# A change to a kernel

A Trainium2 kernel in Tile. Each change is traced through the code before it is run; then its result is given, and at the end why.

## The kernel

This version passes the check below. Parts that the changes do not touch are left out, as marked.

~~~python
import math
from contextlib import ExitStack
import concourse.bass as bass
import concourse.tile as tile
from concourse import mybir
from concourse.bass import ts
from concourse.masks import make_identity
from concourse._compat import with_exitstack
F32 = mybir.dt.float32
AF = mybir.ActivationFunctionType
ALU = mybir.AluOpType
AX = mybir.AxisListType
PSUM = bass.MemoryType.PSUM
DRAM = bass.MemoryType.DRAM
P = 128
LR = 0.001
EPS = 1e-5
TOP_K = 2
N_SHARED = 1
@with_exitstack
def kernel_body(
    ctx: ExitStack,
# ... lines 23 to 31 left out
    w_router_t: bass.AP,
    e_w1t: bass.AP,
    e_b1: bass.AP,
    e_w2t: bass.AP,
    e_b2: bass.AP,
    s_w1t: bass.AP,
# ... lines 38 to 43 left out
):
    nc = tc.nc
    B, S, D = x.shape
    NE = e_b2.shape[0]
    NFC = e_w1t.shape[2] // P
    NX = NE + 1
    NCH = S // P
    NT = B * NCH
    BLK = 4
    NBLK = NT // BLK
    BT = BLK * P
    NTOK = NT * P
    NTL = TOP_K * NTOK // P + NE - 1
    HW = D + 16
    WIN = 32
    ADV = 7
    AHD = ADV
    R = WIN * B
    Q = ADV * B
    C = R + AHD * B
    NR = S * B
    GL = 32
    TOL = 2.0 ** -15
    ALPHA = LR * 2.0 / (B * D)
    SCALE = 1.0 / math.sqrt(N_SHARED + TOP_K / NE)
    const = ctx.enter_context(tc.tile_pool(name="const", bufs=1))
    wpool = ctx.enter_context(tc.tile_pool(name="wpool", bufs=1))
    big = ctx.enter_context(tc.tile_pool(name="big", bufs=1))
    hpool = ctx.enter_context(tc.tile_pool(name="hpool", bufs=1))
    front = ExitStack()
    front.enter_context(tc.manual_schedule())
    ct_sb = const.tile([P, B], F32, name="ct_sb")
    nc.sync.dma_start(ct_sb, c_t)
    wmod_sb = const.tile([P, 6, D], F32, name="wmod_sb")
    nc.scalar.dma_start(wmod_sb, wmod.rearrange("p (m d) -> p m d", d=D))
    x_sb = big.tile([P, NT, D], F32, name="x_sb")
    half = NCH // BLK
    order = [b * half + i for i in range(half) for b in range(B)]
    def tok(ap, j):
        b, i = j // half, j % half
        return ap[b, i * BT:(i + 1) * BT, :].rearrange("(c p) d -> p c d", p=P)
    for j in order:
        nc.sync.dma_start(x_sb[:, ts(j, BLK), :], tok(x, j))
    wkv_sb = const.tile([P, 2 * D], F32, name="wkv_sb")
    nc.scalar.dma_start(wkv_sb, w_kv)
    wq_sb = const.tile([P, D], F32, name="wq_sb")
    nc.scalar.dma_start(wq_sb, w_q)
    a_bufs = [wpool.tile([P, D], F32, name=f"a{i}") for i in range(2)]
    c_bufs = [wpool.tile([P, D], F32, name=f"c{i}") for i in range(2)]
    u_bufs = [wpool.tile([P, D + 2], F32, name=f"u{i}") for i in range(2)]
    v_bufs = [wpool.tile([P, D + 1], F32, name=f"v{i}") for i in range(2)]
    def load_params(wa, wc, u, v, queue):
        queue.dma_start(wa, w1)
        queue.dma_start(u[:, D:D + 1], b1.rearrange("(p o) -> p o", o=1))
        queue.dma_start(wc, w2)
        queue.dma_start(v[:, 0:D], w2t)
        queue.dma_start(v[:, D:D + 1], b2.rearrange("(p o) -> p o", o=1))
    def half_bias(u):
        nc.vector.tensor_scalar(u[:, D + 1:D + 2], u[:, D:D + 1], 0.5, None, ALU.mult)
    def other(bufs, w):
        return bufs[0] if w is bufs[1] else bufs[1]
    load_params(a_bufs[0], c_bufs[0], u_bufs[0], v_bufs[0], nc.scalar)
    iw = const.tile([P, P + NE], F32, name="iw")
    ident, wr_sb = iw[:, 0:P], iw[:, P:P + NE]
    make_identity(nc, ident)
    halves = const.tile([P, 3], F32, name="halves")
# ... lines 110 to 112 left out
    ones = const.tile([P, P], F32, name="ones")
    nc.vector.memset(ones, 1.0)
    minus = const.tile([P, 1], F32, name="minus")
    nc.vector.memset(minus, -ALPHA)
    desc = const.tile([P, 1, NE], F32, name="desc")
    for e in range(NE):
        nc.vector.memset(desc[:, :, e:e + 1], float(NE - e))
    before = const.tile([P, WIN + ADV, B], F32, name="before")
    sw1 = const.tile([P, NFC * P], F32, name="sw1")
    sw2 = const.tile([P, NFC, D], F32, name="sw2")
    eb1 = const.tile([P, NX, NFC], F32, name="eb1")
    eb2 = const.tile([P, BLK, D], F32, name="eb2")
    I32 = mybir.dt.int32
    def iota(name, shape, pattern, base=0, mult=0):
        i = const.tile([P, *shape], I32, name=name + "_i")
        nc.gpsimd.iota(i, pattern=pattern, base=base, channel_multiplier=mult)
        f = const.tile([P, *shape], F32, name=name)
        nc.gpsimd.tensor_copy(f, i)
        return f
    tri = const.tile([P, P], F32, name="tri")
    ends = [const.tile([P, NE // 2 + NE], F32, name=f"ends{i}") for i in range(2)]
    eb1r = const.tile([P, P], F32, name="eb1r")
    wqT = const.tile([P, D], F32, name="wqT")
    ad_bufs = [const.tile([P, D + 1], F32, name=f"ad{i}") for i in range(2)]
    hm_bufs = [const.tile([P, R], F32, name=f"hm{i}") for i in range(2)]
    dl_bufs = [const.tile([P, D], F32, name=f"dl{i}") for i in range(2)]
    el_bufs = [const.tile([P, D], F32, name=f"el{i}") for i in range(2)]
    sums = const.tile([P, 3, 2, Q], F32, name="sums")
# ... lines 141 to 184 left out
    mod = const.tile([P, 6, B], F32, name="mod")
    gb_rep = const.tile([P, B, D], F32, name="gb_rep")
    mv = const.tile([P, NT], F32, name="mv")
    rstd = const.tile([P, NT], F32, name="rstd")
    def ln_stats(pool, j):
        st = pool.tile([P, BLK, 2, 3], F32, name="st")
# ... lines 191 to 195 left out
        both = pool.tile([P, BLK, 2], F32, name="both")
        half_ = pool.tile([P, BLK], F32, name="half_")
        var = pool.tile([P, BLK], F32, name="var")
# ... lines 199 to 205 left out
        g.tensor_tensor(
            rstd[:, c], var, halves[:, 2:3].to_broadcast([P, BLK]), ALU.pow
        )
    def ln_scaled(pool, j):
        xh = pool.tile([P, BLK, D], F32, name="xh")
        for i in range(BLK):
            c = j * BLK + i
            nc.vector.tensor_scalar(
                xh[:, i, :], x_sb[:, c, :], mv[:, c:c + 1], rstd[:, c:c + 1],
                ALU.subtract, ALU.mult,
            )
        return xh
    def ln_turned(pt, xh, j, shift, scale, dst):
        b = j // half
        for i in range(BLK):
            nc.tensor.transpose(pt[:, ts(i, P)], xh[:, i, :], ident)
        nc.scalar.activation(
            dst, pt, AF.Identity, bias=mod[:, shift, b:b + 1], scale=mod[:, scale, b:b + 1]
        )
    hT = hpool.tile([P, NBLK, BT], F32, name="hT")
    ffd = ctx.enter_context(tc.tile_pool(name="ffd", bufs=1, space=DRAM))
    h_sort = ffd.tile([NE * NTOK + P, HW], F32, name="h_sort")
    y_tab = ffd.tile([TOP_K * NTOK, D], F32, name="y_tab")
    e_all = ffd.tile([P, NE, 2 * NFC * P], F32, name="e_all")
    with tc.tile_pool(name="scanbig", bufs=1) as sbig, tc.tile_pool(
        name="kdram", bufs=1, space=DRAM
    ) as kdp, tc.tile_pool(name="s_sb", bufs=2) as sp_:
        kT = sbig.tile([P, S, B], F32, name="kT")
        vT = sbig.tile([P, S, B], F32, name="vT")
        k_dram = kdp.tile([(S + 2 * ADV) * B, D], F32, name="k_dram")
        k_tok = k_dram[0:S * B, :].rearrange("(s b) d -> b s d", b=B)
        g_dram = kdp.tile([NR, NR], F32, name="g_dram")
        kc = kT.rearrange("p s b -> p (s b)")
        vc = vT.rearrange("p s b -> p (s b)")
        PAIR = 2 * ADV - 1
        SHIFT = next(i for i in range(PAIR) if (S + WIN + i) % PAIR in (0, ADV - 1))
        def end(i):
            return (i + 1) * (ADV - 1) + (i + 1) // 2 - SHIFT
        def span(i):
            return min(max(0, end(i) - WIN), S), min(end(i), S)
        NI = next(i for i in range(S) if span(i)[0] == S)
        GI = next(i for i in range(NI) if span(i)[0])
        LG = NI - GI + 1
        PF = 6
        assert end(0) > 0 and span(NI - 1)[1] == S and end(NI) - WIN == S
        def group(g):
            o = span(GI + g - 1)[0]
            return o, span(GI + g)[0] - o
        def load_keys(c, queue):
            t, g0, g1 = k_rows[c % 2], c * GL, min((c + 1) * GL, LG)
# ... lines 256 to 267 left out
        def leaving(i):
            return k_rows[(i - GI) // GL % 2][:, (i - GI) % GL, :]
        def load_products(i, queue):
            (op, pe), (o, e) = span(i - 1), span(i)
            gm = sp_.tile([P, R], F32, name="gm", bufs=PF + 1)
            queue.dma_start(
                gm[0:(pe - op) * B, 0:(e - o) * B], g_dram[op * B:pe * B, o * B:e * B]
            )
            return gm
        k_rows = [sbig.tile([P, GL, D + 2], F32, name=f"k_row{i}") for i in range(2)]
        for i, eng in enumerate((nc.gpsimd, nc.vector)):
            eng.memset(k_rows[i], 0.0)
        FILL = 8
        blank = sbig.tile([P, FILL, HW], F32, name="blank")
        def fill(n):
            r0, r1 = n * P * FILL, min((n + 1) * P * FILL, NE * NTOK + P)
            nr = (r1 - r0) // P
            nc.sync.dma_start(
                h_sort[r0:r1, :].rearrange("(p r) d -> p r d", r=nr), blank[:, 0:nr, :]
            )
        def together(n):
            e, k = n // 2, n % 2
            nc.sync.dma_start(
                e_all[:, e, k * NFC * P:(k + 1) * NFC * P],
                e_w2t[:, e, :, :].rearrange("p c d -> p (c d)") if k else e_w1t[:, e, :],
            )
        early_work = [(together, n) for n in range(2 * NE)] + [
            (fill, n) for n in range(-(-(NE * NTOK + P) // (P * FILL)))
        ]
        ap_ = front.enter_context(tc.tile_pool(name="a_sb", bufs=2))
        aps = front.enter_context(tc.tile_pool(name="a_ps", bufs=2, space=PSUM))
        def bank(name, tag, shape, bufs=2):
            return aps.tile([P, *shape], F32, name=name, tag=tag, bufs=bufs)
        sc = ap_.tile([P, B], F32, name="sc", bufs=1)
        nc.scalar.activation(sc, minus.to_broadcast([P, B]), AF.Silu)
        nc.scalar.activation(sc, ct_sb, AF.Silu)
        for m0, m1 in ((0, 2), (2, 6)):
            pm = bank("pm", "r", [6, B])
            for m in range(m0, m1):
                nc.tensor.matmul(pm[:, m, :], lhsT=wmod_sb[:, m, :], rhs=sc, start=True, stop=True)
            if m0 == 0:
                ln_stats(ap_, order[0])
            else:
                ln_stats(ap_, order[1])
            nc.vector.tensor_copy(mod[:, m0:m1, :], pm[:, m0:m1, :])
            for m in (1, 4):
                if m0 <= m < m1:
                    nc.vector.tensor_scalar_add(mod[:, m, :], mod[:, m, :], 1.0)
        xhs = {}
        def project(j):
            b, s0 = j // half, (j % half) * BT
            for n in range(2):
                pk = bank("pk", "k", [BT], 4)
# ... lines 321 to 330 left out
            kr = ap_.tile([P, BLK, D], F32, name="kr")
            nc.vector.tensor_copy(kr, pr)
            nc.sync.dma_start(tok(k_tok, j), kr)
        GW = Q + R + P
        gw_bufs = [sp_.tile([P, P + GW], F32, name=f"gw{i}", bufs=1) for i in range(4)]
        flat = before.rearrange("p s b -> p (s b)")
        def multiply(r, pg):
            c0, c1 = r * P, min(r * P + GW, NR)
            nc.tensor.matmul(
                pg[:, 0:c1 - c0], lhsT=kc[:, c0:c0 + P], rhs=kc[:, c0:c1],
                start=True, stop=True,
            )
# ... lines 343 to 357 left out
        def gates():
            sgn = ap_.tile([P, 2, B], F32, name="sgn", bufs=1)
            mag = ap_.tile([P, 2, B], F32, name="mag", bufs=1)
            for i, m in enumerate((2, 5)):
                g, x_, y_ = mod[:, m, :], sgn[:, i, :], mag[:, i, :]
                nc.vector.tensor_scalar(x_, g, 0.0, 2.0, ALU.is_ge, ALU.mult)
                nc.vector.tensor_scalar(y_, g, -1.0, None, ALU.mult)
                nc.vector.tensor_tensor(y_, y_, g, ALU.max)
                nc.vector.tensor_scalar(
                    y_, y_, 0.25, SCALE if m == 5 else 1.0, ALU.max, ALU.mult
                )
                nc.vector.scalar_tensor_tensor(g, x_, -1.0, y_, ALU.add, ALU.mult)
        def gb_rows():
            pg = bank("pg", "t", [B, D])
            for b in range(B):
                dg = ap_.tile([P, P], F32, name="dg")
# ... lines 374 to 420 left out
        before = flat
# ... lines 422 to 424 left out
        with tc.tile_pool(name="s_ps", bufs=1, space=PSUM) as sps, tc.manual_schedule():
            def base(i, wa, alone):
                o, e = span(i)
                n = (min(e + AHD, S) - o) * B
                z = sps.tile([P, C + P], F32, name="z")
                nc.tensor.matmul(
                    z[:, 0:n], lhsT=wa, rhs=kc[:, o * B:o * B + n], start=True, stop=alone
                )
                return z
            def values(i, v):
                o, e = span(i)
                n = (e - o) * B
                vb = sp_.tile([P, R], F32, name="vb")
                nc.scalar.activation(
                    vb[:, 0:n], vc[:, o * B:o * B + n], AF.Identity, bias=v[:, D:D + 1],
                    scale=-1.0,
                )
                return vb
            def leave_u(i, dl):
                pu = sps.tile([P, 2 * D + 2], F32, name="pu")
                nc.tensor.matmul(
                    pu[:, 0:D + 2], lhsT=dl, rhs=leaving(i), start=True, stop=True
                )
                return pu
            def leave_v(ad, el):
                pv = sps.tile([P, 2 * D + 2], F32, name="pv")
                nc.tensor.matmul(pv[:, 0:D + 1], lhsT=el, rhs=ad, start=True, stop=True)
                return pv
            def update(bufs, w, p):
                new, n = other(bufs, w), w.shape[1]
                nc.vector.scalar_tensor_tensor(new, p[:, 0:n], -ALPHA, w, ALU.mult, ALU.add)
                return new
            def turn(p, w):
                nc.tensor.transpose(p[:, D + 2:2 * D + 2], w[:, 0:D], ident)
            def turned(bufs, w, p):
                new = other(bufs, w)
                nc.scalar.copy(new, p[:, D + 2:2 * D + 2])
                return new
            def add_changes(cur, old, n, m):
                sq = sp_.tile([P, 2, 2 * Q], F32, name="sq")
                va = sp_.tile([P, 2, Q], F32, name="va")
                ch = sp_.tile([P, 2, 2 * Q], F32, name="ch")
# ... lines 467 to 476 left out
            pt = sps.tile([P, 2 * D + 2], F32, name="pu")
# ... lines 478 to 483 left out
            for i in range(NI):
# ... lines 485 to 490 left out
                y = sps.tile([P, R + P], F32, name="y")
                da = sps.tile([P, D], F32, name="da")
                if prev:
                    ae_p, ad_p, er_p, dz_p, q_p = prev
                    nc.tensor.matmul(
                        z[:, 0:rn], lhsT=dz_p[0:ro, :], rhs=gms.pop(i)[0:ro, 0:rn],
                        start=False, stop=True,
                    )
                    nm = sp_.tile([P, R], F32, name="nm")
# ... lines 500 to 514 left out
                    )
                if i + PF < NI and i:
                    gms[i + PF] = load_products(i + PF, nc.sync)
                if early_work and i >= 9 and i % 3 == 0:
                    do, n = early_work.pop(0)
                    do(n)
                more = todo.pop(0) if todo else None
                if more is not None:
                    pk = sps.tile([P, GW], F32, name="pk")
# ... lines 524 to 528 left out
                ae = sp_.tile([P, 2, C], F32, name="ae", bufs=4)
                at, et = ae[:, 0, :], ae[:, 1, :]
                nc.scalar.activation(at[:, 0:rc], z[:, 0:rc], AF.Silu, bias=u[:, D:D + 1])
                th = sp_.tile([P, R], F32, name="th")
                nc.scalar.activation(
                    th[:, 0:rn], z[:, 0:rn], AF.Tanh, bias=u[:, D + 1:D + 2], scale=0.5
                )
                if more is not None:
                    masked(more, pk)
                mT = sp_.tile([P, R], F32, name="mT")
# ... lines 539 to 541 left out
                nc.tensor.matmul(
                    y[:, 0:rn], lhsT=wc, rhs=at[:, 0:rn], start=not prev, stop=True
                )
                ta = z[:, C:C + P]
# ... lines 546 to 548 left out
                if not last:
                    pg = sps.tile([P, 2, R], F32, name="pg")
# ... lines 551 to 557 left out
                tm = sps.tile([P, P], F32, name="tm")
# ... lines 559 to 568 left out
                dr = sp_.tile([P, D], F32, name="dr")
# ... lines 570 to 576 left out
                er = sp_.tile([P, D], F32, name="er")
                nc.scalar.copy(er[0:rn, :], y[0:rn, R:R + P])
                dz = sp_.tile([P, D], F32, name="dz")
# ... lines 580 to 588 left out
                if q:
                    turn(pv, v_new)
                    wc = turned(c_bufs, wc, pv)
                    u, v = u_new, v_new
                more = todo.pop(0) if todo else None
                if more is not None:
                    pk = sps.tile([P, GW], F32, name="pk")
                    multiply(more, pk)
                    masked(more, pk)
                if qn:
                    dl, el = dl_bufs[i % 2], el_bufs[i % 2]
                    nc.gpsimd.tensor_copy(dl[0:qn, :], dz[0:qn, :])
                    nc.gpsimd.tensor_copy(el[0:qn, :], er[0:qn, :])
                    if prev:
                        m = (span(i + 2)[0] - on) * B if i + 1 < NI else 0
                        add_changes(
                            ae[:, :, 0:qn + m], ae_p[:, :, q:q + qn + m], qn, m
                        )
                prev = (ae, ad, er, dz, q)
                c = (i - GI) // GL + 1
                if (i - GI) % GL == 1 and 1 < c and c * GL < LG:
                    load_keys(c, nc.sync)
            pu, pv = leave_u(NI, dl), leave_v(ad, el)
            u, v = update(u_bufs, u, pu), update(v_bufs, v, pv)
            turn(pu, u)
            turn(pv, v)
            wa, wc = turned(a_bufs, wa, pu), turned(c_bufs, wc, pv)
        assert not early_work
        flag = const.tile([1, 1], mybir.dt.int32, name="flag")
        with tc.tile_pool(name="f_sb", bufs=1) as fp, tc.tile_pool(
            name="f_ps", bufs=1, space=PSUM
        ) as fps:
            worst = fp.tile([P, 6], F32, name="worst")
            nc.vector.tensor_reduce(
                worst, sums.rearrange("p k v q -> p (k v) q"), AX.X, ALU.max
            )
            pf = fps.tile([1, 6, P], F32, name="pf")
            for k in range(6):
                nc.tensor.transpose(pf[:, k, :], worst[:, k:k + 1], ident)
            top = fp.tile([1, 6], F32, name="top")
            nc.vector.tensor_reduce(top, pf, AX.X, ALU.max)
            was, now, val = top[:, 2:4], top[:, 0:2], top[:, 4:6]
            ratio = fp.tile([1, 2], F32, name="ratio")
# ... lines 632 to 634 left out
            rest = fp.tile([1, 2], F32, name="rest")
            nc.vector.tensor_tensor(rest, now, ratio, ALU.mult)
            ok = fp.tile([1, 4], F32, name="ok")
# ... lines 638 to 643 left out
            nc.vector.tensor_scalar(flag, ok[:, 0:1], -1.0, 1.0, ALU.mult, ALU.add)
        again = nc.values_load(flag[0:1, 0:1], min_val=0, max_val=1)
        with tc.If(again > 0):
            load_params(wa, wc, u, v, nc.scalar)
            half_bias(u)
            with tc.tile_pool(name="o_sb", bufs=1) as op_, tc.tile_pool(
                name="o_ps", bufs=1, space=PSUM
            ) as ops:
                with tc.For_i(0, S, 1) as t:
                    kt = op_.tile([P, B], F32, name="kt")
                    nc.vector.tensor_copy(kt, kT[:, bass.ds(t, 1), :].rearrange("p s b -> p (s b)"))
                    vt = op_.tile([P, B], F32, name="vt")
                    nc.vector.tensor_copy(vt, vT[:, bass.ds(t, 1), :].rearrange("p s b -> p (s b)"))
                    pz = ops.tile([P, B], F32, name="pz1")
                    nc.tensor.matmul(pz, lhsT=wa, rhs=kt, start=True, stop=True)
                    a1 = op_.tile([P, B], F32, name="a1")
                    nc.scalar.activation(a1, pz, AF.Silu, bias=u[:, D:D + 1])
                    t1 = op_.tile([P, B], F32, name="t1")
                    nc.scalar.activation(t1, pz, AF.Tanh, bias=u[:, D + 1:D + 2], scale=0.5)
                    m1 = op_.tile([P, B], F32, name="m1")
                    nc.vector.scalar_tensor_tensor(m1, a1, 1.0, t1, ALU.subtract, ALU.mult)
                    d1 = op_.tile([P, B], F32, name="d1")
                    nc.vector.scalar_tensor_tensor(d1, a1, 1.0, m1, ALU.add, ALU.subtract)
                    py = ops.tile([P, B], F32, name="py1")
                    nc.tensor.matmul(py, lhsT=wc, rhs=a1, start=True, stop=True)
                    e1 = op_.tile([P, B], F32, name="e1")
# ... lines 670 to 672 left out
                    pt1 = ops.tile([B, 4, D], F32, name="pt1")
                    for k, src in enumerate((kt, a1, d1, e1)):
                        nc.tensor.transpose(pt1[:, k, :], src, ident)
                    r1 = op_.tile([B, 4, D + 1], F32, name="r1")
                    nc.vector.memset(r1, 1.0)
                    nc.vector.tensor_copy(r1[:, :, 0:D], pt1)
                    pd = ops.tile([B, D], F32, name="pd")
                    nc.tensor.matmul(pd, lhsT=e1, rhs=v[:, 0:D], start=True, stop=True)
                    z1 = op_.tile([B, D], F32, name="z1")
                    nc.vector.scalar_tensor_tensor(z1, pd, 0.5, r1[:, 2, 0:D], ALU.mult, ALU.mult)
                    pu1 = ops.tile([P, D + 2], F32, name="pu1")
# ... lines 684 to 687 left out
                    pv1 = ops.tile([P, 2 * D + 1], F32, name="pv1")
# ... lines 689 to 695 left out
                    for w, p in (
                        (wa, pu1[:, 0:D]), (u[:, D:D + 2], pu1[:, D:D + 2]),
                        (wc, pv1[:, 0:D]), (v, pv1[:, D:2 * D + 1]),
                    ):
                        nc.vector.scalar_tensor_tensor(w, p, -ALPHA, w, ALU.mult, ALU.add)
    ffn = ctx.enter_context(tc.tile_pool(name="ffn", bufs=1))
    with ExitStack() as stage, tc.tile_pool(
        name="e_pa", bufs=3, space=PSUM
    ) as pa, tc.tile_pool(name="e_py", bufs=2, space=PSUM) as epy, tc.tile_pool(
        name="e_pt", bufs=2, space=PSUM
    ) as ept, tc.tile_pool(name="e_pl", bufs=1, space=PSUM) as epl, tc.manual_schedule():
        def small(name, shape, dtype=F32):
            return ffn.tile([P, *shape], dtype, name=name)
        def bank(pool, name, tag, shape):
            return pool.tile([P, *shape], F32, name=name, tag=tag)
        def over_e(v_, n=BLK):
            return v_.unsqueeze(2).to_broadcast([P, n, NE])
        best = small("best", [TOP_K, NT])
        gate = small("gate", [TOP_K, NT])
        hs_all = [small(f"hs_all{j}", [NFC, BT]) for j in range(NBLK)]
        gT = small("gT", [NBLK, P])
        gpad = small("gpad", [NT, P // BLK])
        pl = small("pl", [NT, NE])
        taken = [small(f"taken{j}", [BLK, NE]) for j in range(NBLK)]
        carry = [small(f"carry{j}", [BLK, NE]) for j in range(NBLK + 1)]
        nc.vector.tensor_scalar(
            carry[0], region.unsqueeze(1).to_broadcast([P, BLK, NE]), 1.0 / P, None, ALU.mult
        )
        b2g = small("b2g", [B])
        nc.vector.tensor_tensor(
            b2g, v[:, D:D + 1].to_broadcast([P, B]), mod[:, 2, :], ALU.mult
        )
        pqw = bank(pa, "pqw", "a", [D])
        nc.tensor.matmul(pqw, lhsT=wqT, rhs=wa, start=True, stop=True)
        wqa = small("wqa", [D])
        nc.scalar.copy(wqa, pqw)
        nc.gpsimd.memset(gpad, 0.0)
        nc.gpsimd.memset(gpad[:, :, NE:NX], 1.0)
        qp = ExitStack()
        ep = qp.enter_context(tc.tile_pool(name="q_sb", bufs=2))
        HR = 5
        hrs = [ep.tile([P, BLK, TOP_K, HW], F32, name=f"hr{i}", bufs=1) for i in range(HR)]
        def ids(j, copy):
            copy(
                hrs[j % HR][:, :, :, D:HW],
                rowid[:, ts(j, BLK), :].unsqueeze(3).to_broadcast([P, BLK, TOP_K, HW - D]),
            )
        for j in range(HR):
            ids(j, nc.gpsimd.tensor_copy)
        aq, yq, pyts, mean, hits, ranks = {}, {}, {}, {}, {}, {}
        def mlp_a(j):
            pz = bank(pa, "pz", "a", [BT])
            nc.tensor.matmul(pz, lhsT=wqa, rhs=hT[:, j, :], start=True, stop=True)
            aq[j] = ep.tile([P, BT], F32, name="aq", bufs=6)
            nc.scalar.activation(aq[j], pz, AF.Silu, bias=u[:, D:D + 1])
        def mlp_b(j):
            b = j // half
            py = bank(epy, "pq", "y", [BT])
            nc.tensor.matmul(py, lhsT=wc, rhs=aq.pop(j), start=True, stop=True)
            yq[j] = ep.tile([P, BT], F32, name="yq")
            nc.scalar.activation(
                yq[j], py, AF.Identity, bias=b2g[:, b:b + 1], scale=mod[:, 2, b:b + 1]
            )
        def residual(j):
            pyts[j] = bank(ept, "pyt", "t", [BLK, D])
            y = yq.pop(j)
            for i in range(BLK):
                nc.tensor.transpose(pyts[j][:, i, :], y[:, ts(i, P)], ident)
        def added(j):
            xs = x_sb[:, ts(j, BLK), :]
            nc.vector.tensor_tensor(xs, pyts.pop(j), xs, ALU.add)
        def stats(j):
            st = ep.tile([P, BLK, 6], F32, name="st6")
            ag = ep.tile([P, BLK, 2], F32, name="ag")
            for i in range(BLK):
                nc.vector.bn_stats(st[:, i, :], x_sb[:, j * BLK + i, :])
            for i in range(BLK):
                nc.vector.bn_aggr(ag[:, i, :], st[:, i, :])
            var = ep.tile([P, BLK], F32, name="varq")
            nc.vector.tensor_scalar(var, ag[:, :, 1], EPS, None, ALU.add)
            r = [ep.tile([P, BLK], F32, name=f"r{i}") for i in range(2)]
            bits = ep.tile([P, BLK], I32, name="bits")
            nc.vector.tensor_single_scalar(bits, var.bitcast(I32), 1, ALU.arith_shift_right)
            nc.vector.tensor_scalar(
                r[0].bitcast(I32), bits, -1.0, float(0x5f3759df), ALU.mult, ALU.add
            )
            t = ep.tile([P, BLK], F32, name="tq")
            at = 0
            for _ in range(3):
                nc.vector.tensor_tensor(t, r[at], r[at], ALU.mult)
                nc.vector.scalar_tensor_tensor(t, t, -0.5, var, ALU.mult, ALU.mult)
                nc.vector.scalar_tensor_tensor(r[1 - at], t, 1.5, r[at], ALU.add, ALU.mult)
                at = 1 - at
            nm = ep.tile([P, BLK], F32, name="nmq")
            nc.vector.scalar_tensor_tensor(nm, ag[:, :, 0], -1.0, r[at], ALU.mult, ALU.mult)
            mean[j] = (nm, r[at])
        def turned_rows(j):
            nm, r = mean.pop(j)
            xh = ep.tile([P, BLK, D], F32, name="xh")
            for i in range(BLK):
                nc.scalar.activation(
                    xh[:, i, :], x_sb[:, j * BLK + i, :], AF.Identity, bias=nm[:, i:i + 1],
                    scale=r[:, i:i + 1],
                )
            ln_turned(bank(ept, "pt", "t", [BT]), xh, j, 3, 4, hT[:, j, :])
        def rows(j):
            if j >= HR:
                ids(j, nc.scalar.copy)
            ptrs = []
            for i in range(0, BLK, 2):
                ptr = bank(pa, "ptr", "a", [2, P + NE])
                for k in range(2):
                    nc.tensor.matmul(
                        ptr[:, k, :], lhsT=hT[:, j, ts(i + k, P)], rhs=iw,
                        start=True, stop=True,
                    )
                c = j * BLK + i
                nc.scalar.copy(pl[:, c:c + 2, :], ptr[:, :, P:P + NE])
                ptrs.append(ptr)
            for i in range(0, BLK, 2):
                nc.scalar.copy(
                    hrs[j % HR][:, i:i + 2, :, 0:D],
                    ptrs[i // 2][:, :, 0:P].unsqueeze(2).to_broadcast([P, 2, TOP_K, D]),
                )
        def choose(j):
            c = ts(j, BLK)
            hits[j] = ep.tile([P, TOP_K, BLK, NE], F32, name="hits")
            rest = pl[:, c, :]
            first = ep.tile([P, BLK], F32, name="first")
            for k in range(TOP_K):
# ... lines 826 to 831 left out
                if k + 1 < TOP_K:
                    left = ep.tile([P, BLK, NE], F32, name="left")
# ... lines 834 to 840 left out
        def rank(j):
            rk = bank(epl, "rk", "l", [BLK, NE])
            nc.tensor.matmul(rk, lhsT=tri, rhs=taken[j], start=True, stop=False)
            for d in range(1, BLK):
                nc.tensor.matmul(
                    rk[:, d:BLK, :], lhsT=ones, rhs=taken[j][:, 0:BLK - d, :],
                    start=False, stop=False,
                )
            nc.tensor.matmul(rk, lhsT=ones, rhs=carry[j], start=False, stop=True)
            ranks[j] = rk
        def count(j):
            own = ep.tile([P, NE], F32, name="own")
            nc.vector.tensor_reduce(
                own, taken[j].rearrange("p c e -> p e c"), AX.X, ALU.add
            )
            nc.vector.tensor_tensor(
                carry[j + 1], carry[j], own.unsqueeze(1).to_broadcast([P, BLK, NE]), ALU.add
            )
        def send(j):
            at = ep.tile([P, TOP_K, BLK, NE], F32, name="at")
# ... lines 861 to 864 left out
            place = ep.tile([P, TOP_K, BLK], F32, name="place")
            nc.vector.tensor_reduce(place, at, AX.X, ALU.add)
            place_i = ep.tile([P, TOP_K, BLK], I32, name="place_i", bufs=HR)
            nc.vector.tensor_copy(place_i, place)
            for i in range(BLK):
                for k in range(TOP_K):
                    w = nc.gpsimd.indirect_dma_start(
                        out=h_sort[:, :], out_offset=bass.IndirectOffsetOnAxis(
                            ap=place_i[:, k, i:i + 1], axis=0
                        ),
                        in_=hrs[j % HR][:, i, k, :], in_offset=None,
                        bounds_check=NE * NTOK - 1, oob_is_err=False,
                    )
                    tc.declare_no_dep(w.ins, group="places", reason="places are disjoint")
                    tc.add_to_no_dep_group("places", w.ins)
        ups = [(j, f) for j in range(NBLK) for f in range(NFC)]
        def shared_up(n):
            for _ in range(n):
                if ups:
                    j, f = ups.pop(0)
                    ph = bank(pa, "ph", "a", [BT])
                    nc.tensor.matmul(
                        ph, lhsT=sw1[:, ts(f, P)], rhs=hT[:, j, :], start=True, stop=True
                    )
                    nc.scalar.activation(
                        hs_all[j][:, f, :], ph, AF.Gelu_apprx_tanh, bias=eb1[:, NE, f:f + 1]
                    )
        for j in range(4):
            mlp_a(j)
            if j == 1:
                mlp_b(0)
            if j == 2:
                residual(0)
                added(0)
                mlp_b(1)
        stats(0)
        residual(1)
        added(1)
        turned_rows(0)
        mlp_b(2)
        rows(0)
        stats(1)
        residual(2)
        for j in range(4, NBLK):
            mlp_a(j)
        for j in range(NBLK):
            choose(j)
# ... lines 912 to 914 left out
            if j + 3 < NBLK:
                mlp_b(j + 3)
            if j >= 1:
                shared_up(2)
            if j + 1 < NBLK:
                rows(j + 1)
            if j + 2 < NBLK:
                added(j + 2)
            send(j)
            count(j)
            if j + 2 < NBLK:
                stats(j + 2)
            if j + 3 < NBLK:
                residual(j + 3)
            if j >= 1:
                shared_up(3)
        prob, two, sm = small("prob", [NT, NE]), small("two", [NT]), small("sm", [NT])
        nc.vector.tensor_tensor(prob, pl, over_e(best[:, 0, :], NT), ALU.subtract)
        nc.vector.tensor_tensor(two, best[:, 1, :], best[:, 0, :], ALU.subtract)
        nc.scalar.activation(prob, prob, AF.Exp)
        nc.scalar.activation(two, two, AF.Exp)
        pp = bank(epl, "pp", "l", [NE])
        nc.tensor.matmul(pp, lhsT=ones, rhs=carry[NBLK][:, 0, :], start=True, stop=True)
        cnt = small("cnt", [NE])
        nc.vector.tensor_tensor(cnt, pp, region, ALU.subtract)
        over = small("over", [NE, NT])
        nc.vector.tensor_tensor(
            over, cnt.unsqueeze(2).to_broadcast([P, NE, NT]),
            edge.unsqueeze(1).to_broadcast([P, NE, NT]), ALU.is_gt,
        )
        tiles = small("tiles", [NE])
        nc.vector.tensor_reduce(tiles, over, AX.X, ALU.add)
        nc.vector.tensor_reduce(sm, prob, AX.X, ALU.add)
        nc.vector.reciprocal(gate[:, 0, :], sm)
        nc.vector.tensor_tensor(prob, prob, over_e(gate[:, 0, :], NT), ALU.mult)
        for j in range(NBLK):
            nc.vector.tensor_tensor(
                gpad[:, ts(j, BLK), 0:NE], prob[:, ts(j, BLK), :], taken[j], ALU.mult
            )
        nc.vector.tensor_tensor(gate[:, 1, :], two, gate[:, 0, :], ALU.mult)
        for h in range(2):
            pg = bank(ept, "pg", "t", [NBLK // 2, P])
            for i in range(NBLK // 2):
                j = h * (NBLK // 2) + i
                nc.tensor.transpose(
                    pg[:, i, :], gpad[:, ts(j, BLK), :].rearrange("p c e -> p (c e)"), ident
                )
            nc.scalar.copy(gT[:, h * (NBLK // 2):(h + 1) * (NBLK // 2), :], pg)
        h0 = NE // 2
        nc.vector.tensor_copy(ends[0][:, h0:h0 + NE], tiles)
        at, d = 0, 1
# ... lines 966 to 985 left out
        nc.vector.scalar_tensor_tensor(
            head, gone, float(NTOK // P), head, ALU.mult, ALU.add
        )
        which = small("which", [NTL, 2], I32)
        nc.vector.tensor_scalar(
            which[:, :, 1], head, float(P), float(NE * NTOK), ALU.mult, ALU.min
        )
        whose = small("whose", [NTL])
        nc.vector.tensor_scalar(whose, gone, float(NE - 1), None, ALU.min)
        nc.vector.tensor_copy(which[:, :, 0], whose)
        code = small("code", [NTL, NFC])
        nc.vector.scalar_tensor_tensor(
            code, whose.unsqueeze(2).to_broadcast([P, NTL, NFC]), float(NFC),
            lane[:, 0:NFC].unsqueeze(1).to_broadcast([P, NTL, NFC]), ALU.mult, ALU.add,
        )
        nc.vector.tensor_scalar(code, code, part, None, ALU.is_equal)
        pb = bank(epl, "pb", "l", [NTL, NFC])
        nc.tensor.matmul(
            pb.rearrange("p t f -> p (t f)"), lhsT=eb1r,
            rhs=code.rearrange("p t f -> p (t f)"), start=True, stop=True,
        )
        b1t = small("b1t", [NTL, NFC])
        nc.vector.tensor_copy(b1t, pb)
        qp.close()
        ep = stage.enter_context(tc.tile_pool(name="e_sb", bufs=2))
        def shared_down(c):
            j, i = c // BLK, c % BLK
            py = bank(epy, "ps", "y", [D])
            nc.tensor.matmul(py, lhsT=gT[:, j, :], rhs=eb2[:, i, :], start=True, stop=False)
            for f in range(NFC):
                nc.tensor.matmul(
                    py, lhsT=hs_all[j][:, f, ts(i, P)], rhs=sw2[:, f, :],
                    start=False, stop=(f == NFC - 1),
                )
            sh = ep.tile([P, D], F32, name="sh")
            nc.vector.tensor_tensor(sh, py, gb_rep[:, j // half, :], ALU.mult)
            nc.vector.tensor_tensor(x_sb[:, c, :], x_sb[:, c, :], sh, ALU.add)
        def values(t):
            return [
                nc.sync.value_load(which[0:1, t, i:i + 1], min_val=0, max_val=m)
                for i, m in enumerate((NE - 1, NE * NTOK))
            ]
        def weights(e):
            wt = ep.tile([P, 2, NFC, P], F32, name="wt", bufs=5)
            nc.sync.dma_start(
                wt.rearrange("p k f d -> p (k f d)"),
                e_all[:, bass.ds(e, 1), :].rearrange("p e f -> p (e f)"),
            )
            return wt
        def tokens(at):
            xg = ep.tile([P, HW], F32, name="xg", bufs=6)
            nc.sync.dma_start(xg, h_sort[bass.ds(at, P), :])
            return xg
        def turn_in(xg):
            pt = bank(ept, "pt2", "t", [P])
            nc.tensor.transpose(pt, xg[:, 0:D], ident)
            xT = ep.tile([P, P], F32, name="xT", bufs=3)
            nc.vector.tensor_copy(xT, pt)
            to = ep.tile([P, 1], I32, name="to", bufs=6)
            nc.vector.tensor_copy(to, xg[:, D:D + 1])
            return xT, to
        def up(t, xT, wt):
            ph = bank(pa, "ph2", "a", [NFC, P])
            hs = ep.tile([P, NFC, P], F32, name="hs2", bufs=3)
            for f in range(NFC):
                nc.tensor.matmul(
                    ph[:, f, :], lhsT=wt[:, 0, f, :], rhs=xT, start=True, stop=True
                )
            for f in range(NFC):
                nc.scalar.activation(
                    hs[:, f, :], ph[:, f, :], AF.Gelu_apprx_tanh, bias=b1t[:, t, f:f + 1]
                )
            return hs
        def down(hs, wt, to):
            py = bank(epy, "py2", "y", [P])
            for f in range(NFC):
                nc.tensor.matmul(
                    py, lhsT=hs[:, f, :], rhs=wt[:, 1, f, :], start=(f == 0), stop=(f == NFC - 1)
                )
            yg = ep.tile([P, P], F32, name="yg2", bufs=4)
            nc.vector.tensor_copy(yg, py)
            w = nc.gpsimd.indirect_dma_start(
                out=y_tab[:, :], out_offset=bass.IndirectOffsetOnAxis(ap=to, axis=0),
                in_=yg[:], in_offset=None, bounds_check=TOP_K * NTOK - 1, oob_is_err=False,
            )
            tc.declare_no_dep(w.ins, group="rows", reason="rows of tiles are disjoint")
            tc.add_to_no_dep_group("rows", w.ins)
        AHEAD = 4
        LATE = 16
        vals = [values(t) for t in range(AHEAD)]
        ws = {t: weights(vals[t][0]) for t in range(AHEAD)}
        xs = {t: tokens(vals[t][1]) for t in range(AHEAD)}
        for c in range(NT - LATE):
            shared_down(c)
        downs = list(range(NT - LATE, NT))
        cur = turn_in(xs.pop(0))
        prev = None
        for t in range(NTL):
            if t + AHEAD < NTL:
                e, at = values(t + AHEAD)
                ws[t + AHEAD] = weights(e)
                xs[t + AHEAD] = tokens(at)
            nxt = turn_in(xs.pop(t + 1)) if t + 1 < NTL else None
            hs = up(t, cur[0], ws[t])
            if downs and (t + 1) * LATE // NTL > LATE - len(downs):
                shared_down(downs.pop(0))
            if prev:
                down(*prev)
            prev = (hs, ws.pop(t), cur[1])
            cur = nxt
        down(*prev)
        assert not ups and not downs
        yts = []
        for j in range(NBLK):
            yt = hs_all[j][:, 0:2, :].rearrange("p f (c d) -> p (f c) d", d=TOP_K * D)
            (nc.scalar if j % 2 else nc.sync).dma_start(
                yt,
                y_tab[j * BT * TOP_K:(j + 1) * BT * TOP_K, :].rearrange(
                    "(c p k) d -> p c (k d)", p=P, k=TOP_K
                ),
            )
            yts.append(yt)
        for j in range(NBLK):
            b, yt = j // half, yts[j]
            o = ep.tile([P, BLK, D], F32, name="o", bufs=3)
            for i in range(BLK):
# ... lines 1112 to 1122 left out
def kernel(**inputs):
# ... lines 1124 to 1152 left out
    for name, a in laid.items():
        a = np.ascontiguousarray(a)
        arrays[f"in_{name}_dram"] = a
        args.append(
            nc.dram_tensor(
# ... lines 1158 to 1160 left out
    shape = inputs["L0_attn_x"].shape
    args.append(nc.dram_tensor("out_0_dram", shape, F32, kind="ExternalOutput").ap())
# ... lines 1163 to 1167 left out
~~~

## The check

Each version is built for the chip and then run in the instruction-level simulator with its race detector on. The run must end, and the outputs must be finite and agree with the reference within bounds. A version can fail by a data race, a semaphore race, a deadlock, NaN or inf, wrong values, a read of memory that it has not written, or a refusal by the build. The simulator fills memory that was never written with NaN and refuses most reads of bytes that still belong to an earlier tile. Tile gives a tile its slot at its first write; tiles of one tag take their slots in the order in which the code first writes them, while other ready work may be reordered; a deadlock over slots is found when the kernel is built. The race detector takes semaphore waits and drains, with what follows from them, as order. Queue order serves between TensorE's matmuls and transposes, except in the row-tile case below; on another engine it does not order a compute instruction's write after an earlier compute instruction's read, whatever the distance. It also counts as data races, when nothing orders them, two engines on one PSUM bank and 32-partition quadrant, reads included; two matmuls from different row tiles of one tiling mode into one bank and quadrant; and two Pool instructions in which different Q7 cores both read or both write the same 16 partitions, the cores being counted from each operand's start partition. A wait on an engine's compute instruction covers its earlier compute instructions. Most reads of SBUF or PSUM bytes last written under another tensor's name are refused, padding included.

## Change 1, to the kernel above

~~~diff
--- before.py
+++ after.py
@@ -223,10 +223,13 @@
             dst, pt, AF.Identity, bias=mod[:, shift, b:b + 1], scale=mod[:, scale, b:b + 1]
         )
     hT = hpool.tile([P, NBLK, BT], F32, name="hT")
+    wqa = hpool.tile([P, D], F32, name="wqa")
+    b2g = hpool.tile([P, B], F32, name="b2g")
+    aq = {j: hpool.tile([P, BT], F32, name=f"aq{j}") for j in range(2)}
+    yq = {0: hpool.tile([P, BT], F32, name="yq0")}
     ffd = ctx.enter_context(tc.tile_pool(name="ffd", bufs=1, space=DRAM))
     h_sort = ffd.tile([NE * NTOK + P, HW], F32, name="h_sort")
     y_tab = ffd.tile([TOP_K * NTOK, D], F32, name="y_tab")
-    e_all = ffd.tile([P, NE, 2 * NFC * P], F32, name="e_all")
     with tc.tile_pool(name="scanbig", bufs=1) as sbig, tc.tile_pool(
         name="kdram", bufs=1, space=DRAM
     ) as kdp, tc.tile_pool(name="s_sb", bufs=2) as sp_:
@@ -285,15 +288,7 @@
             nc.sync.dma_start(
                 h_sort[r0:r1, :].rearrange("(p r) d -> p r d", r=nr), blank[:, 0:nr, :]
             )
-        def together(n):
-            e, k = n // 2, n % 2
-            nc.sync.dma_start(
-                e_all[:, e, k * NFC * P:(k + 1) * NFC * P],
-                e_w2t[:, e, :, :].rearrange("p c d -> p (c d)") if k else e_w1t[:, e, :],
-            )
-        early_work = [(together, n) for n in range(2 * NE)] + [
-            (fill, n) for n in range(-(-(NE * NTOK + P) // (P * FILL)))
-        ]
+        blanks = list(range(-(-(NE * NTOK + P) // (P * FILL))))
         ap_ = front.enter_context(tc.tile_pool(name="a_sb", bufs=2))
         aps = front.enter_context(tc.tile_pool(name="a_ps", bufs=2, space=PSUM))
         def bank(name, tag, shape, bufs=2):
@@ -515,9 +510,8 @@
                     )
                 if i + PF < NI and i:
                     gms[i + PF] = load_products(i + PF, nc.sync)
-                if early_work and i >= 9 and i % 3 == 0:
-                    do, n = early_work.pop(0)
-                    do(n)
+                if blanks and i >= 9 and i % 4 == 1:
+                    fill(blanks.pop(0))
                 more = todo.pop(0) if todo else None
                 if more is not None:
                     pk = sps.tile([P, GW], F32, name="pk")
@@ -613,11 +607,32 @@
             turn(pu, u)
             turn(pv, v)
             wa, wc = turned(a_bufs, wa, pu), turned(c_bufs, wc, pv)
-        assert not early_work
+        assert not blanks
         flag = const.tile([1, 1], mybir.dt.int32, name="flag")
+        def query(pz, a, j):
+            nc.tensor.matmul(pz, lhsT=wqa, rhs=hT[:, j, :], start=True, stop=True)
+            nc.scalar.activation(a, pz, AF.Silu, bias=u[:, D:D + 1])
+        def answer(py, y, a, j):
+            b = j // half
+            nc.tensor.matmul(py, lhsT=wc, rhs=a, start=True, stop=True)
+            nc.scalar.activation(
+                y, py, AF.Identity, bias=b2g[:, b:b + 1], scale=mod[:, 2, b:b + 1]
+            )
+        def queries(pool):
+            def bank1(shape):
+                return pool.tile([P, *shape], F32, name="qs", tag="qs", bufs=2)
+            pqw = bank1([D])
+            nc.tensor.matmul(pqw, lhsT=wqT, rhs=wa, start=True, stop=True)
+            nc.scalar.copy(wqa, pqw)
+            nc.gpsimd.tensor_tensor(
+                b2g, v[:, D:D + 1].to_broadcast([P, B]), mod[:, 2, :], ALU.mult
+            )
+            for j in range(2):
+                query(bank1([BT]), aq[j], j)
+            answer(bank1([BT]), yq[0], aq[0], 0)
         with tc.tile_pool(name="f_sb", bufs=1) as fp, tc.tile_pool(
             name="f_ps", bufs=1, space=PSUM
-        ) as fps:
+        ) as fps, tc.manual_schedule():
             worst = fp.tile([P, 6], F32, name="worst")
             nc.vector.tensor_reduce(
                 worst, sums.rearrange("p k v q -> p (k v) q"), AX.X, ALU.max
@@ -625,6 +640,7 @@
             pf = fps.tile([1, 6, P], F32, name="pf")
             for k in range(6):
                 nc.tensor.transpose(pf[:, k, :], worst[:, k:k + 1], ident)
+            queries(fps)
             top = fp.tile([1, 6], F32, name="top")
             nc.vector.tensor_reduce(top, pf, AX.X, ALU.max)
             was, now, val = top[:, 2:4], top[:, 0:2], top[:, 4:6]
@@ -698,6 +714,7 @@
                         (wc, pv1[:, 0:D]), (v, pv1[:, D:2 * D + 1]),
                     ):
                         nc.vector.scalar_tensor_tensor(w, p, -ALPHA, w, ALU.mult, ALU.add)
+                queries(ops)
     ffn = ctx.enter_context(tc.tile_pool(name="ffn", bufs=1))
     with ExitStack() as stage, tc.tile_pool(
         name="e_pa", bufs=3, space=PSUM
@@ -721,20 +738,15 @@
         nc.vector.tensor_scalar(
             carry[0], region.unsqueeze(1).to_broadcast([P, BLK, NE]), 1.0 / P, None, ALU.mult
         )
-        b2g = small("b2g", [B])
-        nc.vector.tensor_tensor(
-            b2g, v[:, D:D + 1].to_broadcast([P, B]), mod[:, 2, :], ALU.mult
-        )
-        pqw = bank(pa, "pqw", "a", [D])
-        nc.tensor.matmul(pqw, lhsT=wqT, rhs=wa, start=True, stop=True)
-        wqa = small("wqa", [D])
-        nc.scalar.copy(wqa, pqw)
+        w2_all = small("w2_all", [NE, NFC, D])
+        nc.sync.dma_start(w2_all, e_w2t)
         nc.gpsimd.memset(gpad, 0.0)
         nc.gpsimd.memset(gpad[:, :, NE:NX], 1.0)
         qp = ExitStack()
         ep = qp.enter_context(tc.tile_pool(name="q_sb", bufs=2))
+        hp = qp.enter_context(tc.tile_pool(name="h_sb", bufs=1))
         HR = 5
-        hrs = [ep.tile([P, BLK, TOP_K, HW], F32, name=f"hr{i}", bufs=1) for i in range(HR)]
+        hrs = [hp.tile([P, BLK, TOP_K, HW], F32, name=f"hr{i}") for i in range(HR)]
         def ids(j, copy):
             copy(
                 hrs[j % HR][:, :, :, D:HW],
@@ -742,20 +754,13 @@
             )
         for j in range(HR):
             ids(j, nc.gpsimd.tensor_copy)
-        aq, yq, pyts, mean, hits, ranks = {}, {}, {}, {}, {}, {}
+        pyts, mean, hits, ranks = {}, {}, {}, {}
         def mlp_a(j):
-            pz = bank(pa, "pz", "a", [BT])
-            nc.tensor.matmul(pz, lhsT=wqa, rhs=hT[:, j, :], start=True, stop=True)
-            aq[j] = ep.tile([P, BT], F32, name="aq", bufs=6)
-            nc.scalar.activation(aq[j], pz, AF.Silu, bias=u[:, D:D + 1])
+            aq[j] = ep.tile([P, BT], F32, name="aq", bufs=4)
+            query(bank(pa, "pz", "a", [BT]), aq[j], j)
         def mlp_b(j):
-            b = j // half
-            py = bank(epy, "pq", "y", [BT])
-            nc.tensor.matmul(py, lhsT=wc, rhs=aq.pop(j), start=True, stop=True)
             yq[j] = ep.tile([P, BT], F32, name="yq")
-            nc.scalar.activation(
-                yq[j], py, AF.Identity, bias=b2g[:, b:b + 1], scale=mod[:, 2, b:b + 1]
-            )
+            answer(bank(epy, "pq", "y", [BT]), yq[j], aq.pop(j), j)
         def residual(j):
             pyts[j] = bank(ept, "pyt", "t", [BLK, D])
             y = yq.pop(j)
@@ -889,17 +894,14 @@
                     nc.scalar.activation(
                         hs_all[j][:, f, :], ph, AF.Gelu_apprx_tanh, bias=eb1[:, NE, f:f + 1]
                     )
-        for j in range(4):
-            mlp_a(j)
-            if j == 1:
-                mlp_b(0)
-            if j == 2:
-                residual(0)
-                added(0)
-                mlp_b(1)
+        residual(0)
+        added(0)
+        mlp_b(1)
+        mlp_a(2)
         stats(0)
         residual(1)
         added(1)
+        mlp_a(3)
         turned_rows(0)
         mlp_b(2)
         rows(0)
@@ -927,7 +929,7 @@
             if j + 3 < NBLK:
                 residual(j + 3)
             if j >= 1:
-                shared_up(3)
+                shared_up(2)
         prob, two, sm = small("prob", [NT, NE]), small("two", [NT]), small("sm", [NT])
         nc.vector.tensor_tensor(prob, pl, over_e(best[:, 0, :], NT), ALU.subtract)
         nc.vector.tensor_tensor(two, best[:, 1, :], best[:, 0, :], ALU.subtract)
@@ -937,6 +939,7 @@
         nc.tensor.matmul(pp, lhsT=ones, rhs=carry[NBLK][:, 0, :], start=True, stop=True)
         cnt = small("cnt", [NE])
         nc.vector.tensor_tensor(cnt, pp, region, ALU.subtract)
+        shared_up(2)
         over = small("over", [NE, NT])
         nc.vector.tensor_tensor(
             over, cnt.unsqueeze(2).to_broadcast([P, NE, NT]),
@@ -1006,7 +1009,9 @@
         )
         b1t = small("b1t", [NTL, NFC])
         nc.vector.tensor_copy(b1t, pb)
+        shared_up(len(ups))
         qp.close()
+        wp = stage.enter_context(tc.tile_pool(name="w_sb", bufs=2))
         ep = stage.enter_context(tc.tile_pool(name="e_sb", bufs=2))
         def shared_down(c):
             j, i = c // BLK, c % BLK
@@ -1017,7 +1022,7 @@
                     py, lhsT=hs_all[j][:, f, ts(i, P)], rhs=sw2[:, f, :],
                     start=False, stop=(f == NFC - 1),
                 )
-            sh = ep.tile([P, D], F32, name="sh")
+            sh = wp.tile([P, D], F32, name="sh")
             nc.vector.tensor_tensor(sh, py, gb_rep[:, j // half, :], ALU.mult)
             nc.vector.tensor_tensor(x_sb[:, c, :], x_sb[:, c, :], sh, ALU.add)
         def values(t):
@@ -1026,12 +1031,9 @@
                 for i, m in enumerate((NE - 1, NE * NTOK))
             ]
         def weights(e):
-            wt = ep.tile([P, 2, NFC, P], F32, name="wt", bufs=5)
-            nc.sync.dma_start(
-                wt.rearrange("p k f d -> p (k f d)"),
-                e_all[:, bass.ds(e, 1), :].rearrange("p e f -> p (e f)"),
-            )
-            return wt
+            w1t = wp.tile([P, NFC * P], F32, name="w1t", bufs=5)
+            nc.sync.dma_start(w1t, e_w1t[:, bass.ds(e, 1), :].rearrange("p e f -> p (e f)"))
+            return w1t
         def tokens(at):
             xg = ep.tile([P, HW], F32, name="xg", bufs=6)
             nc.sync.dma_start(xg, h_sort[bass.ds(at, P), :])
@@ -1044,23 +1046,26 @@
             to = ep.tile([P, 1], I32, name="to", bufs=6)
             nc.vector.tensor_copy(to, xg[:, D:D + 1])
             return xT, to
-        def up(t, xT, wt):
+        def up(t, xT, w1t):
             ph = bank(pa, "ph2", "a", [NFC, P])
             hs = ep.tile([P, NFC, P], F32, name="hs2", bufs=3)
             for f in range(NFC):
                 nc.tensor.matmul(
-                    ph[:, f, :], lhsT=wt[:, 0, f, :], rhs=xT, start=True, stop=True
+                    ph[:, f, :], lhsT=w1t[:, ts(f, P)], rhs=xT, start=True, stop=True
                 )
             for f in range(NFC):
                 nc.scalar.activation(
                     hs[:, f, :], ph[:, f, :], AF.Gelu_apprx_tanh, bias=b1t[:, t, f:f + 1]
                 )
             return hs
-        def down(hs, wt, to):
+        def down(t, hs, to):
+            e = nc.tensor.value_load(which[0:1, t, 0:1], min_val=0, max_val=NE - 1)
             py = bank(epy, "py2", "y", [P])
             for f in range(NFC):
                 nc.tensor.matmul(
-                    py, lhsT=hs[:, f, :], rhs=wt[:, 1, f, :], start=(f == 0), stop=(f == NFC - 1)
+                    py, lhsT=hs[:, f, :],
+                    rhs=w2_all[:, bass.ds(e, 1), f, :].rearrange("p e d -> p (e d)"),
+                    start=(f == 0), stop=(f == NFC - 1),
                 )
             yg = ep.tile([P, P], F32, name="yg2", bufs=4)
             nc.vector.tensor_copy(yg, py)
@@ -1071,7 +1076,7 @@
             tc.declare_no_dep(w.ins, group="rows", reason="rows of tiles are disjoint")
             tc.add_to_no_dep_group("rows", w.ins)
         AHEAD = 4
-        LATE = 16
+        LATE = 20
         vals = [values(t) for t in range(AHEAD)]
         ws = {t: weights(vals[t][0]) for t in range(AHEAD)}
         xs = {t: tokens(vals[t][1]) for t in range(AHEAD)}
@@ -1086,12 +1091,12 @@
                 ws[t + AHEAD] = weights(e)
                 xs[t + AHEAD] = tokens(at)
             nxt = turn_in(xs.pop(t + 1)) if t + 1 < NTL else None
-            hs = up(t, cur[0], ws[t])
+            hs = up(t, cur[0], ws.pop(t))
             if downs and (t + 1) * LATE // NTL > LATE - len(downs):
                 shared_down(downs.pop(0))
             if prev:
                 down(*prev)
-            prev = (hs, ws.pop(t), cur[1])
+            prev = (t, hs, cur[1])
             cur = nxt
         down(*prev)
         assert not ups and not downs
~~~

### Trace

**Step 1. The diff, hunk by hunk.**
- `hpool` gains `wqa`, `b2g`, `aq0`, `aq1` and `yq0`. DRAM `e_all` goes.
- `together` goes and `blanks` holds only the fills.
- The scan calls `fill` when `i % 4 == 1`, where it ran early work at `i % 3 == 0`.
- `query`, `answer` and `queries(pool)` are new, with PSUM tag `qs`, bufs 2. They run in `fps`, now under `tc.manual_schedule()`, and again in `ops` inside the If.
- `w2_all` is new in `ffn`. `hrs` moves to `h_sb`.
- `aq` in `q_sb` goes from `bufs=6` to `bufs=4`. `yq` keeps 2.
- The prologue becomes residual(0), added(0), mlp_b(1), mlp_a(2), stats(0), residual(1), added(1), mlp_a(3), turned_rows(0), mlp_b(2), rows(0).
- `shared_up` counts change, with two further calls after the loop.
- `weights` loads only `w1t` (pool `w_sb`). `down` reads `w2_all` at a TensorE register offset. `LATE` becomes 20.

**Step 2. Sizes.** `er[0:rn, :]` needs R = 32·B ≤ 128, so B ≤ 4. `pg` of `[NBLK // 2, P]` in one bank gives NBLK ≤ 8. `j >= HR` with HR = 5 and `NBLK // 2` make NBLK even and above 5. Old early work of 2·NE + fills fits B = 4, S = 1024, NE = 8: 16 + 33 = 49 jobs. NI is near 1024/6.5, about 158, so multiples of 3 from 9 to 156 give 50 slots. Hence NT = 32 and NBLK = 8 (an inference, since the shapes are not printed). NFC = 4 fits the 32 `ups`.

**Step 3. Are all blanks issued?** The slots are i = 9, 13, ..., 157 or so, about 38, for 33 fills. The last has r0 = 32768, r1 = 32896, nr = 1. `assert not blanks` holds.

**Step 4. PSUM for `queries`.** In `fps`, `pf` takes 3072 bytes, two banks, and `qs` takes two. Each transpose is 512 bytes and stays inside one bank. In `ops`, the printed tiles `pz1`, `py1`, `pt1`, `pd`, `pu1` and `pv1` take one bank each, 6 in all, and `qs` brings it to 8 of 8. `qs` order is pqw, pz0, pz1, py0. pz1 takes pqw's slot, whose reader `nc.scalar.copy(wqa, pqw)` is already written, and py0 takes pz0's, whose Silu is written. That closes.

**Step 5. Do both paths leave good `wqa`, `b2g`, `aq`, `yq`?** `u`, `v`, `wa` and `wc` are closure names, final after the scan. The fallback reloads the same tiles, then `queries(ops)` stands after the For_i at its indentation and rewrites all of them. `hT` has to be complete before either call; its filling lines are left out, but no printed line after the scan writes blocks 0 and 1 before the old `mlp_a` read them. The GpSimd product for `b2g` reads only SBUF (`v`, `mod`), which the engine may do.

**Step 6. `w2_all`.** The DMA writes [P, 8, 4, 128] from `e_w2t`, which has the matching four dims given the old `"p c d -> p (c d)"`. The matmul's `rhs` is [P, 128] at offset e·512 with f fixed, unit step, in one partition row. `which[0:1, t, 0:1]` is written by `nc.vector.tensor_copy(which[:, :, 0], whose)` before `down`. `hs` contracts over partitions as before. Legal.

**Step 7. `ws.pop(t)` in `up`.** Five `w1t` slots serve t to t+4. `weights(t+4)` is written before `up(t)`, and at that point t to t+4 are five live tiles. The tile of t+5 reuses t's after `up(t)`. No fault.

**Step 8. `aq` slots, run by hand.** Does `bufs=4` suffice under `tc.manual_schedule()`, which keeps the written order? The tiles of the tag are now aq2, aq3, aq4, aq5, aq6 and aq7.
- mlp_a(2): slot 0. mlp_a(3): slot 1.
- mlp_b(1) reads the `hpool` tile aq1. mlp_b(2) reads aq2, so slot 0 can be released.
- `for j in range(4, NBLK): mlp_a(j)` is unchanged. j = 4 takes slot 2, j = 5 takes slot 3, j = 6 takes slot 0.
- j = 7: slots 1, 2, 3 and 0 hold aq3, aq4, aq5 and aq6. The oldest, aq3, is read only by `mlp_b(3)`.

`mlp_b(3)` is written as `mlp_b(j + 3)` in the main loop at j = 0, after `choose(0)` and hence after mlp_a(7). No printed line reads aq3 earlier.

**Step 9. Could it resolve anyway?** As bare engine queues, ScalarE might wait while TensorE runs on to `mlp_b(3)`. The slot is handed out at the first write, which is the Silu of mlp_a(7), and its release follows a TensorE matmul that stands behind those transposes, whose `xh` ScalarE writes only after that Silu. The block is under `tc.manual_schedule()`, so `mlp_b(3)` cannot be moved ahead of those transposes on TensorE. The first write waits for a release that comes only behind work waiting for that write.

The old code had 8 tiles and 6 slots: at mlp_a(7) aq3 to aq7 were live, five tiles, which fitted. The new code has the same five live with four slots. Moving aq0 and aq1 out did not lower that peak, as both were already dead by then.

**Step 10. Other tags in the new prologue.** yq1 and yq2 are the first `q_sb` yq tiles. yq1 is read by residual(1) and yq2 by residual(2), before mlp_b(3) wants a slot. `t` banks: pyt0 is read by added(0), pyt1 by added(1), then pt for turned_rows(0), then pyt2. At j = 0, rows(1) uses tag `a` only, and added(2) precedes residual(3). These close.

**Step 11. `shared_up`.** Seven trips of 2 + 2 make 28, then 2, then the remaining 2 before `qp.close()`. Tag `a` banks rotate with immediate readers. `assert not ups` holds.

**Step 12. SBUF.** Near the `q_sb` peak, with 32-byte padding assumed, the printed tiles come to: const 21,664, `wpool` 4,224, `big` 16,384, `hpool` 23,072, `ffn` 99,360, `q_sb` 18,656 and `h_sb` 23,040, in all 206,400 bytes against about 208 KiB. Tiles in left-out lines (constants and the tile-table work) add several KiB, so the total cannot be formed. A refusal for space is possible, not shown.

**Step 13. Weighing.** The printed lines show one definite fault: five `aq` tiles live over four slots in a fixed order, closed by no earlier reader of aq3. It depends on NBLK = 8; with 6 it would just fit. Space is the second risk, with lower weight. The forecast is that the build finds a slot deadlock at the first write of aq7.

Verdict before the run: it deadlocks (chance of passing: 9 in 100).

### Result

The version deadlocked.

~~~text
DeadlockException: Deadlock detected!
Tile aq_10464 (needed by I-10467, InstActivation from kernel.py::614) is waiting for a slot of tag 'aq' (without tag= or offset=, a tile's tag is its name) of pool 'q_sb' (bufs=4); all of that tag's slots are held by aq_10389, aq_10452, aq_10456, aq_10460.
If the tiles on a line above must be live at the same time, raise bufs= for their tag or give some of them another tag.
  line 1168, in kernel: with tile.TileContext(nc) as tc:
~~~

## Trying a fix

Step 8 found this fault. The refused aq_10464 is aq7, whose first write is the Silu in `query` (I-10467). Its four holders are aq3 (aq_10389) and aq4 to aq6 (aq_10452, aq_10456, aq_10460). `mlp_a(7)` has to follow `mlp_b(3)`, which needs no fifth slot.

~~~diff
--- before.py
+++ after.py
@@ -908,5 +908,5 @@
         stats(1)
         residual(2)
-        for j in range(4, NBLK):
+        for j in range(4, min(7, NBLK)):
             mlp_a(j)
         for j in range(NBLK):
@@ -917,4 +917,6 @@
             if j + 3 < NBLK:
                 mlp_b(j + 3)
+            if j + 7 < NBLK:
+                mlp_a(j + 7)
             if j >= 1:
                 shared_up(2)
~~~

At j = 0 `mlp_b(3)` now reads aq3 before `mlp_a(7)` first writes aq7, so four slots suffice; `mlp_b(7)` comes only at j = 4. Block 7 of `hT` is still the original one, and the extra `a` bank is read at once by the Silu. No space is added. The main risks are hidden ones: the SBUF total near 212,992 bytes, and the new TensorE `value_load` with its register offset. Chance of passing: 74 in 100.

The patched version passed the check.

The pass confirms that four `aq` slots suffice once `mlp_b(3)` precedes `mlp_a(7)`, and that neither doubt of the forecast stopped this version, which was not run on a chip. The patch cures the fault for the check. It gives up block 7's early place ahead of `choose(0)`. The "extra `a` bank" is no addition: the same request is only written later. Another place to mend is `bufs=5` for `aq`, but it takes 2,048 bytes more per partition and, with the tiles in left-out lines added to step 12's total, needs room made elsewhere in SBUF.

## Why change 1 failed

By the check's text, a tile gets its slot at its first write, and tiles of one tag are first written in the order of the code. That a slot comes free only after its tile's last access, here its last reader, is inferred, and the runs fit it. Before the change `bufs=6` covered the five tiles that had to live at once. Blocks 0 and 1, moved to `hpool`, were already dead at that peak and so freed nothing there.

On a chip. The build stops while the instructions are being ordered, so no program exists and nothing reaches a chip.

The trace in hindsight. Step 8 decided it, and in step 9 the escape is closed by the transposes of `turned_rows(1)`, whose `xh` ScalarE writes behind aq7's Silu. Step 2's "about 158" is false: with its own B = 4 and S = 1024, `SHIFT` is 3 and `NI` is 162, so its "50 slots" are 51. Step 3's "about 38" is 39, still enough for 33 fills. Step 13's "with 6 it would just fit" is false: blocks 3, 4 and 5 would be live, three tiles over four slots. Step 12's doubt about space did not come about, as the patched version passed with no byte taken away. NBLK = 8 was inferred, and the holders bear it out.

To carry over. When a change lowers `bufs` of a tag in a manually scheduled block because some tiles moved to another pool, count the live tiles at the tag's peak write, since tiles already dead there free no slot.
